# A change to a kernel

A Trainium2 kernel in raw Bass. Each change is traced through the code before it is run; then its result is given, and at the end why.

## The inputs

The reference program's inputs, by name, type and shape:

~~~text
L0_attn_x: float32 [2, 1024, 128]
L0_attn_q_w: float32 [128, 128]
L0_attn_q_b: float32 [128]
L0_attn_k_w: float32 [128, 128]
L0_attn_k_b: float32 [128]
L0_attn_v_w: float32 [128, 128]
L0_attn_v_b: float32 [128]
L0_attn_out_w: float32 [128, 128]
L0_attn_out_b: float32 [128]
L0_attn_proj: float32 [32, 8]
L0_attn_gamma: float32 [128]
L0_attn_beta: float32 [128]
L0_ffn_norm_w: float32 [128]
L0_ffn_wq: float32 [128, 2048]
L0_ffn_keys: float32 [8, 32, 2, 128]
L0_ffn_expert_down: float32 [1024, 128]
L0_ffn_expert_up: float32 [1024, 128]
L1_attn_Wq: float32 [128, 128]
L1_attn_Wk: float32 [128, 128]
L1_attn_Wv: float32 [128, 128]
L1_attn_Wo: float32 [128, 128]
L1_ffn_gate_w: float32 [15, 128]
L1_ffn_fc1_w: float32 [15, 256, 128]
L1_ffn_fc1_b: float32 [15, 256]
L1_ffn_geglu_mult: float32 [15, 128]
L1_ffn_fc2_w: float32 [15, 128, 128]
L1_ffn_fc2_b: float32 [15, 128]
L1_ffn_s_fc1_w: float32 [512, 128]
L1_ffn_s_fc1_b: float32 [512]
L1_ffn_s_geglu_mult: float32 [256]
L1_ffn_s_fc2_w: float32 [128, 256]
L1_ffn_s_fc2_b: float32 [128]
L2_attn_Wq: float32 [2, 128, 128]
L2_attn_Wk: float32 [128, 128]
L2_attn_Wv: float32 [128, 128]
L2_attn_Wo: float32 [128, 256]
L2_ffn_router_weight: float32 [32, 128]
L2_ffn_e_score_bias: float32 [32]
L2_ffn_gate_up_proj: float32 [32, 128, 128]
L2_ffn_down_proj: float32 [32, 128, 64]
L2_ffn_shared_gate_w: float32 [128, 128]
L2_ffn_shared_up_w: float32 [128, 128]
L2_ffn_shared_down_w: float32 [128, 128]
L3_attn_Wq: float32 [128, 1024]
L3_attn_Wk: float32 [128, 1024]
L3_attn_Wv: float32 [128, 1024]
L3_attn_Wg: float32 [128, 1024]
L3_attn_Wa: float32 [128, 16]
L3_attn_ba: float32 [16]
L3_attn_Wo: float32 [1024, 128]
L3_attn_gn_w: float32 [1024]
L3_attn_gn_b: float32 [1024]
L3_ffn_w_gate: float32 [352, 128]
L3_ffn_w_up: float32 [352, 128]
L3_ffn_w_down: float32 [128, 352]
~~~

## The kernel

This version passes the check below. Parts that the changes do not touch are left out, as marked.

~~~python
from contextlib import ExitStack
from itertools import zip_longest
import numpy as np
import concourse.bass as bass
from concourse import mybir
FP32 = mybir.dt.float32
FP32R = mybir.dt.float32r
BF16 = mybir.dt.bfloat16
I32 = mybir.dt.int32
ALU = mybir.AluOpType
ACT = mybir.ActivationFunctionType
AX = mybir.AxisListType
P = 128
B = 2
T = 1024
NT = B * T // P
CT = T // P
GT = 4
# ... lines 19 to 48 left out
""")
COUNTERS = """
    units_in_0 units_in_1 units_in_2 units_in_3 loaded_geglu loaded_swiglu comb_stored
    comb_in_0 comb_in_1 comb_in_2 comb_in_3 comb_in_4
    rows_loaded ro_first_in ro_rest_in loaded set_up f4_loaded f4_cleared f4_scaled f4_rounded f4_turned dh_loaded
    x_in x_in_1 x_in_2 x_in_3
    norm_var_ready norm_std_ready norm_affine
    xn_ready_act xn_ready xn_transposed
    xnT_copied
    stored
"""
class Signal:
    def __init__(self, sem):
        self.sem = sem
        self.base = 1
    def at(self, n):
        return self.base + n
    def passed(self, n):
        self.base += n
class Core:
    def __init__(self, nc, ctx):
# ... lines 70 to 83 left out
        self.measured = False
        self.ident = self.keep("ident", [P, P])
# ... lines 86 to 89 left out
        self.comb_dram = nc.dram_tensor("comb_dram", (PART, B * T), FP32, kind="Internal").ap()
        self.banks = ctx.enter_context(nc.psum_tensor("bank", [P, 8, 512], FP32))
        self.bank = [self.banks[:, i, :] for i in range(8)]
    def keep(self, name, shape, dt=FP32):
        return self.ctx.enter_context(self.nc.sbuf_tensor(name, shape, dt))
    def scratch(self, ctx, name, shape, dt=FP32):
        self.names += 1
        return ctx.enter_context(self.nc.sbuf_tensor(f"{name}_{self.names}", shape, dt))
    def counter(self, name):
        return self.counters[name]
    def x_pieces(self):
        return [self.counter(n) for n in ("x_in", "x_in_1", "x_in_2", "x_in_3")]
    def keep_busy(self, bank, n):
        for _ in range(n):
            self.nc.tensor.matmul(self.bank[bank][:, 0:P], self.ident[:], self.ident[:], start=True, stop=True)
    def load_square_root(self, act):
        self.nc.scalar.activation(self.unused[:], self.ones[:, 0:1], ACT.Sqrt)
def constants(k, x_dram, load=None):
    nc = k.nc
    x_in = k.counter("x_in")
    x_in.base = 0
    with nc.Block() as block:
        @block.sync
        def _(sp):
            for g, piece in enumerate(k.x_pieces()):
                tiles = slice(g * GT, (g + 1) * GT)
                sp.dma_start(k.x[:, tiles, :], x_dram.rearrange("b (c p) d -> p (b c) d", p=P)[:, tiles, :]).then_inc(piece.sem, 16)
            if load is not None:
                load(sp)
        @block.scalar
        def _(act):
            for i, c in enumerate(k.counters[names[0]] for names in k.signals):
                if i % 2 and c is not x_in:
                    act.sem_inc(c.sem, 1)
        @block.vector
        def _(dve):
            for i, c in enumerate(k.counters[names[0]] for names in k.signals):
                if i % 2 == 0 and c is not x_in:
                    dve.sem_inc(c.sem, 1)
        @block.gpsimd
        def _(pool):
            nc.gpsimd.memset(k.ones[:], 1.0)
            nc.gpsimd.drain()
            nc.gpsimd.affine_select(k.ident[:], k.ones[:], pattern=[[1, P]], base=0, channel_multiplier=-1,
                                    compare_op=ALU.is_equal, fill=0.0)
            nc.gpsimd.affine_select(k.causal[:], k.ones[:], pattern=[[1, P]], base=0, channel_multiplier=-1,
                                    compare_op=ALU.is_ge, fill=0.0)
def measure(k, tiles):
    nc = k.nc
    for t in tiles:
        nc.vector.bn_stats(k.stats[:, t, :], k.x[:, t, :])
    nc.vector.drain()
    for t in tiles:
        nc.vector.bn_aggr(k.mv[:, t, :], k.stats[:, t, :])
    nc.vector.drain()
# ... lines 145 to 148 left out
        self.k, self.rms_eps, self.measured = k, rms_eps, k.measured
        k.measured = False
# ... lines 151 to 212 left out
    def passed(self, turn=True, act=NG, dve=NT - NG):
        self.var_ready.passed(self.roots)
        self.std_ready.passed(self.roots)
        self.affine.passed(1)
        self.xn_ready.passed(dve)
        self.xn_ready_act.passed(act)
        self.transposed.passed(NG * turn)
        self.copied.passed(NG * turn)
# ... lines 221 to 224 left out
        block = ctx.enter_context(nc.Block())
        @block.sync
        def _(sp):
            if load is not None:
                load(sp)
        @block.vector
        def _(dve):
            n.vector(dve)
        @block.tensor
        def _(pe):
            if turn:
                n.tensor(pe)
        @block.scalar
        def _(act):
            n.scales(act)
            for g in range(NG if turn else 0):
                n.copy_turned(act, g)
    n.passed(turn)
PK_H, PK_K, PK_TOP = 8, 32, 16
# ... lines 244 to 255 left out
class ProductKeys:
    def __init__(self, k, ctx, x_dram, wqT, keysT, downT, up, norm_w):
        nc = k.nc
        self.simw = k.scratch(ctx, "pk_simw", [P, 2 * PK_H * PK_K])
        self.down = k.scratch(ctx, "pk_down", [P, PK_E])
        self.up = k.scratch(ctx, "pk_up", [P, PK_E // P, P])
        self.pick = k.scratch(ctx, "pk_pick", [P, PK_K, PK_K], FP32R)
        loaded, folded, scaled = k.counter("loaded"), k.counter("pk_folded"), k.counter("pk_scaled")
        rest_loaded = k.counter("rows_loaded")
        self.normed = n_ = Norm(k, ctx, RMS_EPS)
        with ExitStack() as inner:
            wq = k.scratch(inner, "pk_wq", [P, 2 * PK_H, P])
            keys = k.scratch(inner, "pk_keys", [P, 2 * PK_H, PK_K])
            nw = k.scratch(inner, "pk_norm_w", [P, 1])
            def load(sp):
                sp.dma_start(nw[:], norm_w).then_inc(loaded.sem, 16)
                sp.dma_start(wq[:], wqT.rearrange("(h c) d -> c h d", c=P)).then_inc(loaded.sem, 16)
                sp.dma_start(keys[:], keysT).then_inc(loaded.sem, 16)
                sp.dma_start(self.down[:], downT).then_inc(rest_loaded.sem, 16)
                sp.dma_start(self.up[:], up.rearrange("(c p) d -> p c d", p=P)).then_inc(rest_loaded.sem, 16)
            constants(k, x_dram, load)
            block = inner.enter_context(nc.Block())
            @block.scalar
            def _(act):
                n_.scales(act)
            @block.gpsimd
            def _(pool):
                for at in range(0, P, PK_K):
                    rows = slice(at, at + PK_K)
                    own = k.ident[rows, rows].unsqueeze(1 + (at // PK_K + 1) % 2).to_broadcast([PK_K, PK_K, PK_K])
                    nc.gpsimd.tensor_tensor(self.pick[rows, :, :], own, own, ALU.mult)
            @block.tensor
            def _(pe):
                k.keep_busy(1, 24)
                pe.wait_ge(loaded.sem, loaded.at(48))
                for h in range(2 * PK_H):
                    ins = nc.tensor.matmul(k.bank[0][:, h * PK_K:(h + 1) * PK_K], wq[:, h, :], keys[:, h, :],
                                           start=True, stop=True)
                ins.then_inc(folded.sem, 1)
            @block.vector
            def _(dve):
                for g, piece in enumerate(k.x_pieces()):
                    dve.wait_ge(piece.sem, piece.at(16))
                    measure(k, range(g * GT, (g + 1) * GT))
                n_.measured = True
                n_.vector(dve)
                dve.wait_ge(loaded.sem, loaded.at(48))
                dve.wait_ge(folded.sem, folded.at(1))
                nc.vector.tensor_scalar(self.simw[:], k.bank[0][:], nw[:, 0:1], None,
                                        ALU.mult).then_inc(scaled.sem, 1)
                dve.wait_ge(rest_loaded.sem, rest_loaded.at(32))
                nc.vector.tensor_scalar(self.down[:], self.down[:], nw[:, 0:1], None, ALU.mult)
        for piece in k.x_pieces():
            piece.passed(16)
        rest_loaded.passed(32)
        loaded.passed(48)
        folded.passed(1)
        scaled.passed(1)
def product_key_ffn(k, pk, load=None):
    nc = k.nc
# ... lines 316 to 319 left out
    (sim, sim_out, sim_high, sim_low, sim_t, sim_t_out, best_ready, second, cand_ready, sums, sums_out, masked,
     paired, combined, added_out, hidden, gelu, weighted, product, product_out, rest_found,
     least_ready, added, below, last_paired, last_added, last_weighted) = [k.counter(n) for n in names]
# ... lines 323 to 328 left out
        n_ = pk.normed if scaled_before else Norm(k, ctx, RMS_EPS)
# ... lines 330 to 345 left out
        block = ctx.enter_context(nc.Block())
        @block.sync
        def _(sp):
            if load is not None:
                load(sp)
# ... lines 351 to 726 left out
    k.measured = True
# ... lines 728 to 741 left out
PART = P // 2
# ... lines 743 to 757 left out
class ExpertInputs:
# ... lines 759 to 765 left out
        self.loaded = k.counter("loaded_" + m.tag)
# ... lines 767 to 769 left out
    def load(self, sp):
# ... lines 771 to 784 left out
        for sig in self.units_in:
# ... lines 786 to 795 left out
def experts_ffn(k, ew, load_next=None):
# ... lines 797 to 809 left out
     rounded, hidden, down, down_out, turned, added, stored) = [k.counter(n) for n in names]
# ... lines 811 to 823 left out
    with ExitStack() as ctx:
# ... lines 825 to 836 left out
        block = ctx.enter_context(nc.Block())
# ... lines 838 to 846 left out
        def _(sp):
            def store_comb(g):
                sp.wait_ge(comb_out.sem, comb_out.at(g + 1))
                sp.dma_start(k.comb_dram[0:C, group_of(g)], comb_rows[0:C, g % 2, :]).then_inc(stored.sem, 16)
            def spread_comb(i):
                g, u = divmod(i, U)
                if u == 0:
                    sp.wait_ge(stored.sem, stored.at(16 * (g + 1)))
                if i >= COMB_SLOTS:
                    sp.wait_ge(weighted.sem, weighted.at(i - COMB_SLOTS + 1))
                for h in range(m.halves):
                    rows = slice(h * P // m.halves, (h + 1) * P // m.halves)
                    c = u * m.halves + h
                    sp.dma_start(comb[rows, i % COMB_SLOTS, :], k.comb_dram[c:c + 1, group_of(g)]
                                 .to_broadcast([P // m.halves, 512])).then_inc(comb_in[i % COMB_SLOTS].sem, 16)
            store_comb(0)
            for i in range(ALL):
                if i in STORE:
                    store_comb(STORE[i])
                spread_comb(i)
                if i == U // 2 and load_next is not None:
                    load_next(sp)
        @block.gpsimd
        def _(pool):
            def leave_low(u):
                pool.wait_ge(w_high.sem, w_high.at(u + 1))
                nc.gpsimd.tensor_tensor(low[:, u, :], raw[:, u, 0:3 * P], high[:, u, :].bitcast(FP32),
                                        ALU.subtract).then_inc(w_low_pool.sem, 1)
            def split_hidden(i):
                pool.wait_ge(rounded.sem, rounded.at(i + 1))
                nc.gpsimd.tensor_tensor(hid_low[:, i % HB, :], hid[:, i % HB, :], hid_high[:, i % HB, :].bitcast(FP32),
                                        ALU.subtract).then_inc(hidden.sem, 1)
            pool.wait_ge(copied.sem, copied.at(1))
            nc.gpsimd.memset(tok[:], 0.0).then_inc(cleared.sem, 1)
            EARLY = POOL_UNITS // 2
            if new:
                for u in range(EARLY):
                    leave_low(u)
            for i in range(ALL):
                if new and EARLY + i < POOL_UNITS:
                    leave_low(EARLY + i)
                split_hidden(i)
# ... lines 889 to 1206 left out
    for sig in (var_ready, std_ready, affine, cleared):
        sig.passed(1)
    for sig in (logits, shifted, exped):
        sig.passed(2)
    for sig in (xn_ready_act, transposed, copied, x_rounded, x_low_ready, comb_ready, comb_t, comb_out, down_out, turned,
                added):
        sig.passed(NG)
    stored.passed(16 * NG)
    for slot, sig in enumerate(comb_in):
# ... lines 1216 to 1220 left out
    for sig in (gate_done, up_done, gated, product, weighted, rounded, hidden, down):
        sig.passed(ALL)
    k.measured = True
FV_H, FV_D, FV_M = 16, 8, 32
FV_G = P // FV_M
FV_GR = FV_H // FV_G
FV_V = P // FV_G
FV_LN_EPS = 1e-6
def favor_attention(k, a):
# ... lines 1230 to 1237 left out
    H, D, M, G, V, NGR = FV_H, FV_D, FV_M, FV_G, FV_V, FV_GR
    SLOTS = 3
    with ExitStack() as ctx:
        n_ = Norm(k, ctx)
# ... lines 1242 to 1246 left out
        log_scale, own = s("log_scale", [P, 1]), s("own", [P, G])
# ... lines 1248 to 1258 left out
        rows = ((vb, "fv_vb"), (ob, "fv_ob"), (gamma, "fv_gamma"), (beta, "fv_beta"))
        n_loads, n_rows = 16 * len(loads), 16 * len(rows)
        rows_loaded = k.counter("rows_loaded")
        block = ctx.enter_context(nc.Block())
        bank = k.bank
# ... lines 1264 to 1270 left out
        part = lambda h: slice(h * M, (h + 1) * M)
        LAST = CT - 1
        turned = lambda n: n - n // CT
        ENDS = (4, 8, 12, 14, 16)
        BEGINS = (0,) + ENDS[:-1]
        POOLED = len(ENDS) - 1
        @block.sync
        def _(sp):
            for to, name in loads:
                sp.dma_start(to[:], a[name]).then_inc(loaded.sem, 16)
            for to, name in rows:
                sp.dma_start(to[:], a[name].to_broadcast([P, P])).then_inc(rows_loaded.sem, 16)
        @block.gpsimd
        def _(pool):
# ... lines 1285 to 1293 left out
            def finish(i):
                tiles = slice(BEGINS[i], ENDS[i])
# ... lines 1296 to 1607 left out
    k.measured = True
# ... lines 1609 to 1613 left out
    for sig in (var_ready, std_ready, rstd_ready):
        sig.passed(len(ENDS))
    final.passed(POOLED)
    for sig in (v_ps, v_out):
        sig.passed(NG)
    for sig in (proj, squared, maps, features):
        sig.passed(2 * NG)
    for sig in (scores, masked, sums, sums_out, sums_tok, attn, attn_t, attn_t_out, out, res, val_set):
        sig.passed(NT)
    for sig in (k_tok, k_tok_out, state_ps, state_new):
        sig.passed(NT - B)
PO_H, PO_D = 16, 8
PO_EPS = 1e-6
def position_attention(k, a):
# ... lines 1628 to 1630 left out
    loaded, x_t, x_t_out, qkv, qkv_out, prod_ready, weights, weighted, attn_t, attn_t_out, out, added = [
        k.counter(n) for n in names]
    H, D = PO_H, PO_D
# ... lines 1634 to 1636 left out
        n_ = Norm(k, ctx)
# ... lines 1638 to 1643 left out
        block = ctx.enter_context(nc.Block())
        bank = k.bank
# ... lines 1646 to 1652 left out
        def _(sp):
            sp.dma_start(w[:], a["po_w"]).then_inc(loaded.sem, 16)
            sp.dma_start(wo[:], a["po_wo"]).then_inc(loaded.sem, 16)
            sp.dma_start(angle[:], a["po_angle"]).then_inc(loaded.sem, 16)
        @block.gpsimd
        def _(pool):
            def multiply(c):
                pool.wait_ge(qkv_out.sem, qkv_out.at(c + 1))
                if c >= 2:
                    pool.wait_ge(weights.sem, weights.at(c - 1))
                q, key = qk[:, c % QK, :, 0:P], qk[:, c % QK, :, P:2 * P]
                nc.gpsimd.tensor_tensor(prod[:, c % 2], q.unsqueeze(2).to_broadcast([P, B, B, P]),
                                        key.unsqueeze(1).to_broadcast([P, B, B, P]), ALU.mult).then_inc(prod_ready.sem, 1)
            def weigh(c):
                pool.wait_ge(weights.sem, weights.at(c + 1))
                if c >= 2:
                    pool.wait_ge(attn_t.sem, attn_t.at(c - 1))
                nc.gpsimd.tensor_tensor(weighted_v[:, c % 2].rearrange("p a j (h d) -> p a (j h) d", d=D),
                                        sim[:, c % 2].rearrange("p a j h -> p a (j h)").unsqueeze(3)
                                        .to_broadcast([P, B, B * H, D]),
                                        v[:, c % QK].rearrange("p j (h d) -> p (j h) d", d=D).unsqueeze(1)
                                        .to_broadcast([P, B, B * H, D]), ALU.mult).then_inc(weighted.sem, 1)
            for c in range(CT + 1):
                if c < CT:
                    multiply(c)
                if c >= 1:
                    weigh(c - 1)
# ... lines 1680 to 1725 left out
        def _(act):
            def read_x(c):
                act.wait_ge(x_t.sem, x_t.at(c + 1))
                nc.scalar.copy(xT(c), x_ps(c)).then_inc(x_t_out.sem, 1)
            def read(c):
                act.wait_ge(qkv.sem, qkv.at(c + 1))
                if c >= QK:
                    act.wait_ge(weighted.sem, weighted.at(c - QK + 1))
                nc.scalar.activation(qk[:, c % QK], qkv_ps(c)[:, :, 0:2 * P], ACT.Relu)
                nc.scalar.copy(v[:, c % QK], qkv_ps(c)[:, :, 2 * P:3 * P]).then_inc(qkv_out.sem, 1)
            def read_turned(c):
                act.wait_ge(attn_t.sem, attn_t.at(c + 1))
                if c >= 2:
                    act.wait_ge(out.sem, out.at(c - 1))
                nc.scalar.copy(at_T[:, c % 2].rearrange("p b d -> p (b d)"), attn_ps).then_inc(attn_t_out.sem, 1)
            n_.roots_of(act)
            read_x(0)
            read_x(1)
            for c in range(CT + 2):
                if c < CT:
                    read(c)
                if c >= 2:
                    read_turned(c - 2)
                if c + 2 < CT:
                    read_x(c + 2)
# ... lines 1751 to 1790 left out
    n_.passed(turn=False, act=0, dve=NT)
    loaded.passed(48)
    for sig in (x_t, x_t_out, qkv, qkv_out, prod_ready, weights, weighted, attn_t, attn_t_out, out, added):
        sig.passed(CT)
    k.measured = True
RO_H = 2
ROPE_BASE = 10000.0
def rope_attention(k, a, f4):
# ... lines 1799 to 1805 left out
    H, R = RO_H, RO_H + 1
    SCALE = float(P) ** -0.5
    with ExitStack() as ctx:
# ... lines 1809 to 1814 left out
        rot, part = s("rot", [P, R, T]), s("part", [P, 2, 512])
# ... lines 1816 to 1821 left out
        def load(sp):
# ... lines 1823 to 1829 left out
        norm(k, load=load)
        block = ctx.enter_context(nc.Block())
        bank = k.bank
# ... lines 1833 to 1836 left out
        def _(pool):
            f4.clear(pool)
            nc.gpsimd.drain()
            nc.gpsimd.memset(zeros[:], 0.0)
            nc.gpsimd.tensor_copy(ident16[:], k.ident[:])
            nc.gpsimd.drain()
            nc.gpsimd.affine_select(mask16[:], zeros[:], pattern=[[-1, P]], base=0, channel_multiplier=1,
                                    compare_op=ALU.is_ge, fill=-BIG).then_inc(set_up.sem, 1)
            with pool.Fori(0, B) as b:
                pool.wait_ge(v_ps.sem, v_ps.at(b))
                nc.gpsimd.tensor_copy(xb[:], k.xnT[:, bass.ts(b, T)]).then_inc(x_in.sem, 1)
            f4.round(pool)
# ... lines 1849 to 1969 left out
        def _(dve):
            f4.find_scales(dve)
            dve.wait_ge(first_in.sem, first_in.at(32))
            with dve.Fori(0, B) as b:
                n = 0
                for half in range(2):
                    if half == 1:
                        dve.wait_ge(rest_in.sem, rest_in.at(64))
                    cols = slice(half * 512, (half + 1) * 512)
# ... lines 1979 to 2040 left out
    for sig in (x_in, v_ps, v_out):
        sig.passed(B)
    for sig in (proj, turned):
        sig.passed(B * 2 * R)
    for sig in (scores, maxed, exped, probs_t, low_out, summed, normed):
        sig.passed(B * U)
    high_out.passed(B * HIGH)
    for sig in (out_t, out_t_out, out, added):
# ... lines 2049 to 2110 left out
class Fp4Weights:
    def __init__(self, k, ctx, a):
        nc = k.nc
        self.up = k.scratch(ctx, "f4_up", [P, 2, F4_I])
        self.down = k.scratch(ctx, "f4_down", [P, 3, P])
        self.rows = k.scratch(ctx, "f4_rows", [P, 2, 3, P])
        self.cols = k.scratch(ctx, "f4_cols", [P, F4_I])
        self.k, self.dram, self.loaded = k, a, k.counter("f4_loaded")
    def load(self, sp):
# ... lines 2120 to 2128 left out
    def find_scales(self, dve):
        nc, loaded, cleared, scaled = self.k.nc, self.loaded, self.k.counter("f4_cleared"), self.k.counter("f4_scaled")
# ... lines 2131 to 2143 left out
    def round(self, pool):
        nc, scaled, rounded = self.k.nc, self.k.counter("f4_scaled"), self.k.counter("f4_rounded")
# ... lines 2146 to 2170 left out
        for c, (at, n) in enumerate(F4_CHUNKS):
# ... lines 2172 to 2178 left out
        for c, (at, n) in enumerate(F4_CHUNKS):
            nc.scalar.copy(self.down[0:n, c, :], k.bank[2][0:n, c * P:(c + 1) * P])
    def passed(self):
        self.loaded.passed(16 * 7)
        for name, n in (("f4_cleared", 1), ("f4_scaled", 2), ("f4_rounded", 2), ("f4_turned", 1)):
            self.k.counter(name).passed(n)
def fp4_ffn(k, f4, out_dram=None):
    nc, last, stored = k.nc, out_dram is not None, k.counter("stored")
# ... lines 2187 to 2189 left out
        k.counter(n) for n in names]
    S = 2
# ... lines 2192 to 2195 left out
    with ExitStack() as ctx:
        s = lambda name, shape: k.scratch(ctx, "f4_" + name, shape)
        n_ = Norm(k, ctx)
# ... lines 2199 to 2203 left out
        block = ctx.enter_context(nc.Block())
        bank = k.bank
# ... lines 2206 to 2208 left out
        def _(sp):
            if last:
                for i in range(NS):
                    tiles = slice(i * S, (i + 1) * S)
                    sp.wait_ge(added.sem, added.at(i + 1))
                    sp.dma_start(out_dram.rearrange("b (c p) d -> p (b c) d", p=P)[:, tiles, :],
                                 k.x[:, tiles, :]).then_inc(stored.sem, 16)
                sp.wait_ge(stored.sem, stored.at(16 * NS))
# ... lines 2217 to 2391 left out
    k.measured = not last
    n_.passed(turn=False, act=NT - ON_DVE, dve=0)
    for sig in (x_up, x_rounded, x_t, x_copied, x_peaked):
# ... lines 2395 to 2397 left out
    for sig in (h_up, h_t, out, added, h_peaked):
        sig.passed(NS)
    for sig in (products, gated, hidden, h_t_out):
        sig.passed(S * NS)
DE_H, DE_D = 16, 64
DE_PAIRS = DE_H // 2
# ... lines 2404 to 2416 left out
def decay_heads(k, a, x_parts, values, stats):
    nc = k.nc
    D, NP, H = DE_D, DE_PAIRS, DE_H
    NU = NP * NG
# ... lines 2421 to 2423 left out
    (loaded, x_high, x_low, wv_high_ready, wv_low_ready, tables, logits, absolute, soft, alpha_ready, cum, diff, decays,
     cols_ready, rows_ps, rows_act, rows_dve, v_ps, v_act, v_dve, rest_ready) = [k.counter(n) for n in names]
# ... lines 2426 to 2428 left out
    (qk_loaded, w_high_ready, w_low_ready, proj, half, qk_ready, query_decay, scaled, k_tok, k_tok_out, v_decayed, scores,
     exponents, exped, weighted, state_ps, states, o_ps_ready, o_out) = [k.counter(n) for n in names]
    names = ("do_loaded", "do_wg_high", "do_wg_low", "do_moments", "do_means", "do_var", "do_std", "do_gates_ps", "do_gates",
             "do_gated", "do_out", "do_added")
# ... lines 2433 to 2439 stand in the diff
        n_ = Norm(k, ctx)
# ... lines 2441 to 2444 left out
        z, az, ln, la = [s(n, [P, NT * H]) for n in ("z", "az", "ln", "la")]
# ... lines 2446 to 2455 stand in the diff
        kT, qs = s("k", [P, 2, 512]), s("qs", [P, 3, 512])
# ... lines 2457 to 2460 left out
        st = s("states", [P, B, CT, P])
        G = NP * B
# ... lines 2463 to 2472 left out
        block = ctx.enter_context(nc.Block())
        bank = k.bank
        query_ps, key_ps, score_ps, o_ps, state_bank = bank[0], bank[1], bank[2:4], bank[6], bank[7]
# ... lines 2476 to 2479 left out
        place = lambda n: (*divmod(n, NG), GROUPS[n % NG])
        @block.sync
        def _(sp):
            sp.dma_start(wa[:], a["de_wa"]).then_inc(loaded.sem, 16)
            sp.dma_start(ba[:], a["de_ba"].to_broadcast([P, H])).then_inc(loaded.sem, 16)
            sp.dma_start(wv[:], a["de_wv"]).then_inc(loaded.sem, 16)
# ... lines 2486 to 2492 stand in the diff
            sp.dma_start(gn_w, a["de_gn_w"]).then_inc(out_loaded.sem, 16)
            sp.dma_start(gn_b, a["de_gn_b"]).then_inc(out_loaded.sem, 16)
            sp.dma_start(mean_w, a["de_mean"]).then_inc(out_loaded.sem, 16)
            def spread_sums(n):
# ... lines 2497 to 2504 stand in the diff
            for n in range(NU):
                spread_sums(n)
        @block.gpsimd
        def _(pool):
            pool.wait_ge(n_.xn_ready.sem, n_.xn_ready.at(NT - NG))
# ... lines 2510 to 2520 stand in the diff
            def split_weights(p):
                pool.wait_ge(w_high_ready.sem, w_high_ready.at(p + 1))
                nc.gpsimd.tensor_tensor(w_low[:, p % 2, :], w[:, p, :], w_high[:, p % 2, :].bitcast(FP32),
                                        ALU.subtract).then_inc(w_low_ready.sem, 1)
            def decay_values(n):
                p, q, g = place(n)
                if n >= 2:
                    pool.wait_ge(state_ps.sem, state_ps.at(n - 1))
                nc.gpsimd.tensor_tensor(
# ... lines 2530 to 2532 left out
                    ALU.mult).then_inc(v_decayed.sem, 1)
# ... lines 2534 to 2545 left out
            nc.gpsimd.tensor_tensor(wv_low[:], wg, wv_high[:].bitcast(FP32), ALU.subtract).then_inc(wg_low_ready.sem, 1)
        @block.tensor
        def _(pe):
# ... lines 2549 to 2559 left out
            def turn_decays():
                pe.wait_ge(cols_ready.sem, cols_ready.at(1))
# ... lines 2562 to 2566 left out
            def project_values(t):
# ... lines 2568 to 2574 left out
                for c in range(2):
# ... lines 2576 to 2581 left out
                    half_w = slice(c * 512, (c + 1) * 512)
                    multiply_parts(nc, value_banks[m % 3][:], [part[:, tokens] for part in x_parts],
                                   (wv_high[:, half_w], wv_low[:, half_w])).then_inc(v_ps.sem, 1)
            def project_query(n):
                p, q, g = place(n)
# ... lines 2587 to 2593 stand in the diff
                p, q, g = place(n)
                if n >= 1:
                    pe.wait_ge(k_tok_out.sem, k_tok_out.at(n))
                multiply_parts(nc, key_ps[:], (w_high[:, p % 2, P:2 * P], w_low[:, p % 2, P:2 * P]),
                               [part[:, g * 512:(g + 1) * 512] for part in x_parts]).then_inc(proj.sem, 1)
            def turn_keys(n):
                pe.wait_ge(qk_ready.sem, qk_ready.at(2 * n + 2))
# ... lines 2601 to 2611 stand in the diff
                for j in range(GT):
                    at = slice(j * P, (j + 1) * P)
                    for h in range(2):
                        own = slice(h * D, (h + 1) * D)
                        ins = nc.tensor.matmul(score_ps[h][:, at], kT[own, n % 2, at], qf[own, n % 2, at], start=True,
                                               stop=True)
                ins.then_inc(scores.sem, 1)
            def state_sums(n):
                pe.wait_ge(k_tok_out.sem, k_tok_out.at(n + 1))
                pe.wait_ge(v_decayed.sem, v_decayed.at(n + 1))
                if n >= 1:
                    pe.wait_ge(states.sem, states.at(n))
# ... lines 2624 to 2628 left out
                ins.then_inc(state_ps.sem, 1)
            def attend(n):
                p, q, g = place(n)
                if n >= 1:
                    pe.wait_ge(o_out.sem, o_out.at(n))
                pe.wait_ge(scaled.sem, scaled.at(n + 1))
                pe.wait_ge(states.sem, states.at(n + 1))
# ... lines 2636 to 2645 left out
                ins.then_inc(o_ps_ready.sem, 1)
            def project_gates(m):
# ... lines 2648 to 2651 left out
                multiply_parts(nc, gates_banks[m % AHEAD][:], (wv_high[:, pairs], wv_low[:, pairs]),
                               [part[:, g * 512:(g + 1) * 512] for part in x_parts]).then_inc(gates_ps.sem, 1)
# ... lines 2654 to 2666 left out
            for t in range(NT):
                project_values(t)
                if t == 4:
                    sum_logs()
                if t == 11:
# ... lines 2672 to 2682 stand in the diff
                if n + 1 < NU:
                    project_query(n + 1)
                    project_key(n + 1)
                score(n)
# ... lines 2687 to 2693 stand in the diff
                    project_gates(0)
                    pe.wait_ge(k_tok_out.sem, k_tok_out.at(NU))
# ... lines 2696 to 2698 left out
            attend(NU - 1)
            pe.wait_ge(weighted.sem, weighted.at(2 * NU))
# ... lines 2701 to 2711 left out
        def _(act):
# ... lines 2713 to 2717 left out
            def round_weights(p):
                if p >= 2:
                    act.wait_ge(proj.sem, proj.at(2 * NG * (p - 1)))
                nc.scalar.copy(w_high[:, p % 2, :], w[:, p, :]).then_inc(w_high_ready.sem, 1)
# ... lines 2722 to 2725 left out
            def read_keys(n):
                act.wait_ge(k_tok.sem, k_tok.at(n + 1))
# ... lines 2728 to 2742 left out
            def read_attention(n):
                p, q, g = place(n)
                act.wait_ge(o_ps_ready.sem, o_ps_ready.at(n + 1))
                nc.scalar.copy(values[:, p, g * 512:(g + 1) * 512], o_ps[:]).then_inc(o_out.sem, 1)
# ... lines 2747 to 2753 left out
            nc.scalar.copy(wv_high[:], wv[:]).then_inc(wv_high_ready.sem, 1)
            for g in range(NG):
                act.wait_ge(n_.transposed.sem, n_.transposed.at(g + 1))
                nc.scalar.copy(x_parts[0][:, g * 512:(g + 1) * 512], bank[g][:]).then_inc(x_high.sem, 1)
# ... lines 2758 to 2766 left out
            nc.scalar.activation(flat(expcum), flat(ncum), ACT.Exp, scale=-1.0).then_inc(decays.sem, 1)
# ... lines 2768 to 2771 left out
            for h in range(2):
                own = slice(h * D, (h + 1) * D)
                ins = nc.scalar.activation(total[own, :, :], totals[own, :, :, h], ACT.Exp)
# ... lines 2775 to 2778 left out
            for m in range(10, 2 * NT, 2):
                read_values(m)
# ... lines 2781 to 2788 stand in the diff
                if n + 1 < NU:
                    tanh_half(n + 1)
                decay_scores(n)
                if n + 1 < NU:
# ... lines 2793 to 2797 left out
                if n == NU - NG:
                    act.wait_ge(out_loaded.sem, out_loaded.at(80))
                    nc.scalar.copy(wv_high[:], wg).then_inc(wg_high_ready.sem, 1)
            act.wait_ge(weighted.sem, weighted.at(2 * NU - 2))
# ... lines 2802 to 2804 left out
            act.wait_ge(weighted.sem, weighted.at(2 * NU))
# ... lines 2806 to 2813 left out
        def _(dve):
# ... lines 2815 to 2820 left out
            def silu(n):
                for i, ps in enumerate((query_ps, key_ps)):
                    dve.wait_ge(half.sem, half.at(2 * n + i + 1))
# ... lines 2824 to 2831 stand in the diff
                dve.wait_ge(exped.sem, exped.at(2 * n + h + 1))
                nc.vector.tensor_tensor(pr[:, n % 2, h, :], score_ps[h][:], ex[:, n % 2, h, :], ALU.mult).then_inc(weighted.sem, 1)
            def step_states(n):
                p, q, g = place(n)
                b = g // 2
                dve.wait_ge(state_ps.sem, state_ps.at(n + 1))
# ... lines 2838 to 2846 left out
                ins.then_inc(states.sem, 1)
            def measure_heads(n):
                p, q, g = place(n)
                dve.wait_ge(o_out.sem, o_out.at(n + 1))
# ... lines 2851 to 2899 left out
            for g in range(NG):
                part = slice(g * 512, (g + 1) * 512)
                dve.wait_ge(x_high.sem, x_high.at(g + 1))
                dve.wait_ge(n_.copied.sem, n_.copied.at(g + 1))
                nc.vector.tensor_tensor(x_parts[1][:, part], bank[g][:], x_parts[0][:, part].bitcast(FP32),
                                        ALU.subtract).then_inc(x_low.sem, 1)
# ... lines 2906 to 2917 left out
            nc.vector.scalar_tensor_tensor(la[:], z[:], -1.0, ln[:], op0=ALU.mult, op1=ALU.subtract).then_inc(alpha_ready.sem, 1)
# ... lines 2919 to 2922 left out
            dve.wait_ge(tables.sem, tables.at(1))
            nc.vector.tensor_copy(cols[:, :, CUM], by_tile(gate_bank[:, 0:NT * H]))
            nc.vector.drain()
            nc.vector.tensor_tensor(flat(rest), gate_bank[:, NT * H:2 * NT * H], flat(ncum), ALU.add).then_inc(diff.sem, 2)
# ... lines 2927 to 2936 stand in the diff
                read_values(m)
# ... lines 2938 to 2945 stand in the diff
                if n + 1 < NU:
# ... lines 2947 to 2950 left out
                if n + 1 < NU:
# ... lines 2952 to 2962 left out
    k.measured = True
# ... lines 2964 to 2967 left out
    for sig in (wg_high_ready, wg_low_ready, moments, means, var_ready, std_ready):
        sig.passed(1)
    added.passed(NG)
    for sig in (gates_ps, gates, gated, out):
        sig.passed(NG * NP)
    for sig in (x_high, x_low, rows_ps):
        sig.passed(NG)
    for sig in (wv_high_ready, wv_low_ready, logits, absolute, soft, alpha_ready, cum, cols_ready, rest_ready):
# ... lines 2976 to 2985 stand in the diff
        sig.passed(NT)
# ... lines 2987 to 2993 stand in the diff
def program(nc, a, out):
# ... lines 2995 to 3019 left out
def lay_out(inputs):
# ... lines 3021 to 3032 left out
    mult = np.concatenate([f["L1_ffn_geglu_mult"], f["L1_ffn_s_geglu_mult"].reshape(2, P)])
# ... lines 3034 to 3041 left out
    up = np.concatenate([gu[:, :, 1].reshape(16, P, P), f["L2_ffn_shared_up_w"][None]])
# ... lines 3043 to 3090 left out
~~~

## The check

Each version is built for the chip and then run in the instruction-level simulator with its race detector on. The run must end, and the outputs must be finite and agree with the reference within bounds. A version can fail by a data race, a semaphore race, a deadlock, NaN or inf, wrong values, a read of memory that it has not written, or a refusal by the build. The simulator fills memory that was never written with NaN and refuses most reads of bytes that still belong to an earlier tile.

## Change 1, to the kernel above

~~~diff
--- before.py
+++ after.py
@@ -2433,7 +2433,7 @@
     (out_loaded, wg_high_ready, wg_low_ready, moments, means, var_ready, std_ready, gates_ps, gates, gated, out,
      added) = [k.counter(n) for n in names]
     GROUPS = (0, 2, 1, 3)
-    CUM, _, DEC_HIGH, DEC_LOW = [slice(i * H, (i + 1) * H) for i in range(4)]
+    CUM, DEC = slice(0, H), slice(H, 2 * H)
     SPREAD = 3
     stored, spread = k.counter("comb_stored"), [k.counter(n) for n in COMB_IN[:SPREAD]]
     with ExitStack() as ctx:
@@ -2446,10 +2446,9 @@
         ncum, rest, expcum = [s(n, [P, NT, H]) for n in ("ncum", "rest", "expcum")]
         total = s("total", [P, NT, NP])
         cols = s("cols", [P, NT, P])
-        rows = s("rows", [P, NT * P], FP32R)
-        pick_queries = s("pick_queries", [P, H, D], FP32R)
         cum_of = s("cum_of", [P, SPREAD, 2, 512])
-        cum_rows = cum_of[0:H].rearrange("p a h n -> p (a h n)")[:, 0:NT * P]
+        decay_of = s("decay_of", [P, SPREAD, 512])
+        sum_rows = cum_of[0:2 * H].rearrange("p a h n -> p (a h n)")[:, 0:NT * P]
         w = s("w", [P, NP, 2 * P])
         w_high, w_low = s("w_high", [P, 2, 2 * P], FP32R), s("w_low", [P, 2, 2 * P], FP32R)
         th, qf = s("th", [P, 2, 512]), s("qf", [P, 2, 512])
@@ -2486,7 +2485,7 @@
             sp.dma_start(w[:], a["de_w"]).then_inc(qk_loaded.sem, 16)
             sp.wait_ge(rows_act.sem, rows_act.at(2))
             sp.wait_ge(rows_dve.sem, rows_dve.at(2))
-            sp.dma_start(k.comb_dram[0:H, :], cum_rows).then_inc(stored.sem, 16)
+            sp.dma_start(k.comb_dram[0:2 * H, :], sum_rows).then_inc(stored.sem, 16)
             sp.wait_ge(rows_ps.sem, rows_ps.at(NG))
             sp.dma_start(wg, a["de_wg"]).then_inc(out_loaded.sem, 16)
             sp.dma_start(wo, a["de_wo"].rearrange("(c p) d -> p c d", p=P)).then_inc(out_loaded.sem, 16)
@@ -2497,8 +2496,12 @@
                 p, q, g = place(n)
                 if n >= SPREAD:
                     sp.wait_ge(exped.sem, exped.at(2 * (n - SPREAD + 1)))
+                    sp.wait_ge(scaled.sem, scaled.at(n - SPREAD + 1))
                 for h in range(2):
                     head = 2 * p + h
+                    sp.dma_start(decay_of[h * D:(h + 1) * D, n % SPREAD, :],
+                                 k.comb_dram[H + head:H + head + 1, g * 512:(g + 1) * 512]
+                                 .to_broadcast([D, 512])).then_inc(spread[n % SPREAD].sem, 16)
                     sp.dma_start(cum_of[:, n % SPREAD, h, :], k.comb_dram[head:head + 1, g * 512:(g + 1) * 512]
                                  .to_broadcast([P, 512])).then_inc(spread[n % SPREAD].sem, 16)
             sp.wait_ge(stored.sem, stored.at(16))
@@ -2510,11 +2513,8 @@
             nc.gpsimd.memset(cols[:], 0.0).then_inc(tables.sem, 1)
             pool.wait_ge(wv_high_ready.sem, wv_high_ready.at(1))
             nc.gpsimd.tensor_tensor(wv_low[:], wv[:], wv_high[:].bitcast(FP32), ALU.subtract).then_inc(wv_low_ready.sem, 1)
-            column = lambda part, n: k.ident[:, part].unsqueeze(2).to_broadcast([P, H, n])
-            nc.gpsimd.tensor_tensor(pick_queries[:], column(DEC_HIGH, D), column(DEC_LOW, D),
-                                    ALU.add).then_inc(tables.sem, 1)
             def mask_sums(n):
-                pool.wait_ge(spread[n % SPREAD].sem, spread[n % SPREAD].at(32 * (n // SPREAD + 1)))
+                pool.wait_ge(spread[n % SPREAD].sem, spread[n % SPREAD].at(64 * (n // SPREAD + 1)))
                 both = cum_of[:, n % SPREAD].rearrange("p h (g n) -> p (h g) n", n=P)
                 nc.gpsimd.affine_select(both, both, pattern=[[0, 2 * GT], [1, P]], base=0, channel_multiplier=-1,
                                         compare_op=ALU.is_ge, fill=-BIG).then_inc(exponents.sem, 1)
@@ -2587,7 +2587,7 @@
                 if q == 0:
                     pe.wait_ge(w_low_ready.sem, w_low_ready.at(p + 1))
                 if n >= 1:
-                    pe.wait_ge(scaled.sem, scaled.at(n))
+                    pe.wait_ge(qk_ready.sem, qk_ready.at(2 * n - 1))
                 multiply_parts(nc, query_ps[:], (w_high[:, p % 2, 0:P], w_low[:, p % 2, 0:P]),
                                [part[:, g * 512:(g + 1) * 512] for part in x_parts]).then_inc(proj.sem, 1)
             def project_key(n):
@@ -2601,11 +2601,6 @@
                 for j in range(GT):
                     ins = nc.tensor.transpose(key_ps[:, j * P:(j + 1) * P], kT[:, n % 2, j * P:(j + 1) * P], k.ident[:])
                 ins.then_inc(k_tok.sem, 1)
-            def spread_query_decay(n):
-                p, q, g = place(n)
-                pe.wait_ge(qk_ready.sem, qk_ready.at(2 * n + 1))
-                nc.tensor.matmul(query_ps[:], pick_queries[:, 2 * p:2 * p + 2, :].rearrange("p h d -> p (h d)"),
-                                 rows[:, g * 512:(g + 1) * 512], start=True, stop=True).then_inc(query_decay.sem, 1)
             def score(n):
                 if n >= 1:
                     pe.wait_ge(weighted.sem, weighted.at(2 * n))
@@ -2672,11 +2667,10 @@
                     turn_decays()
             pe.wait_ge(rows_act.sem, rows_act.at(2))
             pe.wait_ge(rows_dve.sem, rows_dve.at(2))
-            pe.wait_ge(tables.sem, tables.at(3))
+            pe.wait_ge(tables.sem, tables.at(2))
             project_query(0)
             project_key(0)
             turn_keys(0)
-            spread_query_decay(0)
             pe.wait_ge(v_act.sem, v_act.at(NT))
             pe.wait_ge(v_dve.sem, v_dve.at(NT))
             for n in range(NU):
@@ -2687,7 +2681,6 @@
                 state_sums(n)
                 if n + 1 < NU:
                     turn_keys(n + 1)
-                    spread_query_decay(n + 1)
                 if n + 1 == NU:
                     pe.wait_ge(wg_low_ready.sem, wg_low_ready.at(1))
                     pe.wait_ge(scaled.sem, scaled.at(NU))
@@ -2781,8 +2774,7 @@
                 if m in (24, 26):
                     i = (m - 24) // 2
                     act.wait_ge(rows_ps.sem, rows_ps.at(i + 1))
-                    nc.scalar.copy(cum_rows[:, i * 512:(i + 1) * 512], bank[i][0:H, :])
-                    nc.scalar.copy(rows[:, i * 512:(i + 1) * 512], bank[i][:]).then_inc(rows_act.sem, 1)
+                    nc.scalar.copy(sum_rows[:, i * 512:(i + 1) * 512], bank[i][0:2 * H, :]).then_inc(rows_act.sem, 1)
             tanh_half(0)
             read_keys(0)
             for n in range(NU):
@@ -2824,8 +2816,9 @@
                     nc.vector.scalar_tensor_tensor((qf, kT)[i][:, n % 2, :], th[:, i, :], 1.0, ps[:], op0=ALU.add,
                                                    op1=ALU.mult).then_inc(qk_ready.sem, 1)
             def scale_queries(n):
-                dve.wait_ge(query_decay.sem, query_decay.at(n + 1))
-                nc.vector.tensor_tensor(qs[:, n % 3, :], qf[:, n % 2, :], query_ps[:], ALU.mult).then_inc(scaled.sem, 1)
+                dve.wait_ge(spread[n % SPREAD].sem, spread[n % SPREAD].at(64 * (n // SPREAD + 1)))
+                nc.vector.tensor_tensor(qs[:, n % 3, :], qf[:, n % 2, :], decay_of[:, n % SPREAD, :],
+                                        ALU.mult).then_inc(scaled.sem, 1)
             def weigh(n, h):
                 if h == 0:
                     dve.wait_ge(scores.sem, scores.at(n + 1))
@@ -2927,10 +2920,7 @@
             read_values(9)
             read_values(11)
             dve.wait_ge(decays.sem, decays.at(1))
-            nc.vector.tensor_copy(cols[:, :, DEC_HIGH].bitcast(FP32R), expcum[:])
-            nc.vector.drain()
-            nc.vector.tensor_tensor(cols[:, :, DEC_LOW].bitcast(FP32R), expcum[:], cols[:, :, DEC_HIGH],
-                                    ALU.subtract).then_inc(cols_ready.sem, 1)
+            nc.vector.tensor_copy(cols[:, :, DEC], expcum[:]).then_inc(cols_ready.sem, 1)
             dve.wait_ge(decays.sem, decays.at(2))
             nc.vector.memset(state_bank[:], 0.0).then_inc(tables.sem, 1)
             for m in range(13, 2 * NT, 2):
@@ -2938,8 +2928,7 @@
                 if m in (25, 27):
                     i = 2 + (m - 25) // 2
                     dve.wait_ge(rows_ps.sem, rows_ps.at(i + 1))
-                    nc.vector.tensor_copy(cum_rows[:, i * 512:(i + 1) * 512], bank[i][0:H, :])
-                    nc.vector.tensor_copy(rows[:, i * 512:(i + 1) * 512], bank[i][:]).then_inc(rows_dve.sem, 1)
+                    nc.vector.tensor_copy(sum_rows[:, i * 512:(i + 1) * 512], bank[i][0:2 * H, :]).then_inc(rows_dve.sem, 1)
             silu(0)
             scale_queries(0)
             for n in range(NU):
@@ -2976,10 +2965,10 @@
         sig.passed(1)
     for sig in (decays, rows_act, rows_dve):
         sig.passed(2)
-    tables.passed(3)
+    tables.passed(2)
     stored.passed(16)
     for i, sig in enumerate(spread):
-        sig.passed(32 * len(range(i, NU, SPREAD)))
+        sig.passed(64 * len(range(i, NU, SPREAD)))
     diff.passed(3)
     v_ps.passed(2 * NT)
     for sig in (v_act, v_dve):
@@ -2987,7 +2976,7 @@
     for sig in (w_high_ready, w_low_ready):
         sig.passed(NP)
     exponents.passed(NU)
-    for sig in (query_decay, scaled, k_tok, k_tok_out, v_decayed, scores, state_ps, states, o_ps_ready, o_out):
+    for sig in (scaled, k_tok, k_tok_out, v_decayed, scores, state_ps, states, o_ps_ready, o_out):
         sig.passed(NU)
     for sig in (proj, half, qk_ready, exped, weighted):
         sig.passed(2 * NU)
~~~

### Trace

1. The hunks, in order.
 - Column slices: `DEC_HIGH`, `DEC_LOW` become `DEC = slice(H, 2 * H)`, columns 16..31 of `cols`.
 - Buffers: `rows` and `pick_queries` go; `decay_of` [128, 3, 512] comes; `cum_rows` (16 partitions) becomes `sum_rows` (32 partitions of `cum_of`).
 - SP: stores 32 rows to `comb_dram`; `spread_sums` gains a `scaled` wait and two DMAs per unit on `spread[n % 3]`.
 - Pool: `pick_queries` work and one `tables` increment go; the `mask_sums` threshold moves from 32 to 64.
 - PE: `project_query` waits on `qk_ready` instead of `scaled`; `spread_query_decay` goes; `tables` wait 3 becomes 2.
 - ACT and DVE: one copy into `sum_rows` replaces two; `scale_queries` waits on `spread` and reads `decay_of`; DVE writes `cols[:, :, DEC]` in one copy.
 - Totals: `tables` 2, `spread` 64 per unit, `query_decay` dropped.

2. Space per partition. `rows` held 16*128*4 = 8192 bytes and `pick_queries` 16*64*4 = 4096. `decay_of` takes 3*512*4 = 6144. The sum falls by 6144 bytes, so no shortage arises here.

3. Shape of `sum_rows`. `cum_of[0:32]` flattens to 3*2*512 = 3072 columns, cut to NT*P = 2048. `bank[i][0:32, :]` is 32x512. `comb_dram` is (PART, B*T) = (64, 2048), so rows 0:32 fit, and the DMA shapes are both 32x2048. Start partitions are 0 on both sides.

4. Does the row content match? `cols` is [tile, column], `CUM` at 0..15, now `DEC` at 16..31. The turn puts column j on partition j of `bank[i]`, so partition 16+head holds the decay of that head. The DMA reads `H + head`, with head = 2p+h at most 15, row at most 31. The old `DEC_HIGH` was columns 32..47, and `pick_queries` took identity columns of that range, which agrees with the transposed layout. The old query multiplier on partition h*64..h*64+63 was head 2p+h; the new destination `decay_of[h * D:(h + 1) * D]` is the same. The fp32 value replaces a high/low pair; whether the turn in `turn_decays` keeps fp32 cannot be read (lines 2562 to 2566), but `CUM` already travels through it as plain fp32, and cum accuracy sufficed. Values agree.

5. Unused columns of `cols`: the Pool memset to 0.0 covers all, with `tables` increment 1. The DVE line `dve.wait_ge(tables.sem, tables.at(1))` precedes the `CUM` copy, and the `DEC` copy is later on DVE. `cols_ready` increments on the `DEC` copy. Is the earlier `CUM` copy complete by then? A `nc.vector.drain()` follows it directly, so yes. `pe.wait_ge(cols_ready.sem, cols_ready.at(1))` covers both.

6. The semaphore `tables`: formerly memset (Pool), `pick_queries` (Pool), `state_bank` memset (DVE), total 3. Now Pool 1, DVE 1. DVE's increment comes after its own wait for `tables.at(1)`, so the `at(1)` wait is met only by Pool's memset. The PE `at(2)` wait needs both. Other printed waits on `tables` are none; the total `tables.passed(2)` agrees.

7. Store path. SP waits `rows_act.at(2)` and `rows_dve.at(2)`. ACT does i = 0, 1 and DVE i = 2, 3, each copy carrying one increment. All four 512-column parts are therefore written before the store reads them. Previously the first of two ACT copies had no increment of its own; now each does.

8. Overwriting of `cum_of` by the spreads: `sp.wait_ge(stored.sem, stored.at(16))` stands before the loop `for n in range(NU)`, so the store has finished reading, and DRAM holds the rows before any spread reads them. The store's 32 partitions against old 16 changes no count: a DMA adds 16 in all, as the Trainium skill's DMA page says.

9. `spread` counts. NU = 8*4 = 32. Unit n adds 4 DMAs of 16 = 64 to slot n%3. Unit 0 ends slot 0 at 64, unit 3 at 128, unit 30 at 704. Waits ask 64*(n//3+1): 64, 128, 704. Can increments of unit n+3 help a wait for unit n? Unit n+3's DMAs are issued after `exped.at(2*(n+1))`, which follows `mask_sums(n)`, which waited for unit n's full 64. They are also issued after `scaled.at(n+1)`, incremented by `scale_queries(n)` after its own wait. Both waiters are thus past before further increments. Finals: slots 0 and 1 have 11 units (704), slot 2 has 10 (640), as `64 * len(range(i, NU, SPREAD))` gives.

10. `decay_of` reuse. SP for n = 3 waits `scaled.at(1)`, the completion of `scale_queries(0)`, before writing slot 0. For n = 31 it waits `scaled.at(29)`, the completion of unit 28. The indices match. The `cum_of` guard is unchanged.

11. Query bank. `project_query(n)` writes `query_ps`. Its readers were `tanh_half` on ACT, `silu` on DVE (i = 0), and the removed scale. The new wait is `qk_ready.at(2n-1)`; for n = 1 it is at(1), the silu of the query for unit 0. For n = 31 it is at(61) = 2*30+1. `silu` i = 0 waits `half.at(2n+1)`, which is ACT's read of `query_ps`, so ACT too is finished. This closes the bank collision question for those readers.

12. What else did the wait `scaled.at(n)` cover? `qf[:, n % 2]` is written by `silu(n)` on DVE and read by `scale_queries(n-2)` on DVE and by `score(n-2)` on PE. `silu(n)` waits `half`, from ACT's `tanh_half(n)`, which waits `proj`. Previously `proj` for n implied `scaled.at(n)`; now it implies `qk_ready.at(2n-1)`. For the DVE read by `scale_queries(n-2)`: it precedes `silu(n)` by two units in DVE order, and the completion is seen through the chain `qk_ready.at(2n-1)`, incremented by `silu(n-1)`. Does completion of `silu(n-1)` imply `scale_queries(n-2)` is complete? The printed prologue is `silu(0)`, `scale_queries(0)`, and later DVE work follows. The skill calls VectorE a strict FIFO whose next op starts after the pipe empties, so the completion of `silu(n-1)` implies that of the older `scale_queries(n-2)`.

13. `score(n-2)` reading `qf`: `project_query(n)` sits after `score(n-2)` on PE, as the loop `project_query(n + 1)`, `project_key(n + 1)`, `score(n)` shows. The matmuls complete in program order, so `proj` for n follows `score(n-2)`.

14. `qs[:, n % 3]` is written by `scale_queries(n)` and read by `attend(n-3)`. Formerly `scale_queries(n)` waited on `query_decay(n)`, incremented on PE by `spread_query_decay(n)`, which followed earlier PE work including `attend(n-3)`. That ordering has been removed. What now orders `scale_queries(n)` after `attend(n-3)`? DVE itself runs `silu(n)` before it, and that waits `half.at(2n+2)`, fed by `proj` of `project_key(n)`. In the PE loop at trip n-1, `project_key(n)` is issued. The tail `attend(NU - 1)` after the loop indicates that trip m attends m-1, so `attend(n-3)` is in trip n-2, before `project_key(n)`. PE order and the `proj` to `half` chain close it. The `silu`-before-`scale_queries` order is printed for 0; the later order lies in 2947 to 2950 and 2952 to 2962, but `qf` could not be right otherwise.

15. Read-after-write: `scale_queries` reads `qf` written by `silu` on the same engine. Formerly the wait `query_decay.at(n+1)` came after PE's `qk_ready.at(2*n+1)`, so DVE's own write was confirmed through PE. Now `spread` carries no relation to `silu(n)`. For n = 0 the printed code is `silu(0)` then `scale_queries(0)`. `silu` is a loop of i = 0 (writes `qf`) and i = 1 (writes `kT`), so one DVE op, preceded by a `half` wait, stands between. Is that ordered for the race detector? The Trainium skill's VectorE page says one intervening DVE op removes the stale read on silicon, yet also that a same-engine read-after-write is treated as needing a semaphore. No drain or `qk_ready` wait appears in the printed `scale_queries`: its first line is the `spread` wait, then the op.

16. Can another chain confirm the `qf` write? The i = 1 branch waits `half.at(2n+2)`, which depends on `project_key(n)` and ACT, neither of which waits on `qk_ready.at(2n+1)`: `project_key(n)` waits `k_tok_out.at(n)`, an earlier unit. For n = 0 the spread DMAs depend on `rows_act`, `rows_dve` and `stored`, all before `silu(0)`. So nothing carries back the completion of the `qf` write. The suspicion stays open for `silu(0)` and `scale_queries(0)`, adjacent in printed lines on every schedule. The passing code drains between dependent DVE ops (`measure`, and the old `DEC_HIGH` pair), which agrees with a detector that demands it.

17. Deadlock: SP's `scaled.at(n-2)` wait for unit n needs `scale_queries(n-3)`, which needs spread n-3 and `silu`. No cycle appears. The operands are legal: three SBUF fp32 tensors starting at partition 0.

18. Weighing: counts, rows, slots and bank reuse close. The one open access is the DVE read of `qf[:, 0, :]` in `scale_queries(0)` after the write in `silu(0)`, whose round trip through PE left with `query_decay`. The forecast is a data race, with doubt because one op stands between.

Verdict before the run: it fails with a data race (chance of passing: 34 in 100).

### Result

The version failed with a data race.

~~~text
RaceCondition: Single-core race (core 0)
READ(dh_qf_282) without proper synchronization with prior op WRITE(dh_qf_282) which is DVE instruction #3458, but this READ is only synchronized with DVE instructions through #3455.
Prior Instruction I-25962 : DVE TensorScalarPtr wait:S[pk_rest__or__fv_rstd__or__dh_half]>=71 out=[dt.float32@dh_qf_282_set:[[1024, 128], [1, 512]]] in=[dt.float32@dh_th_281_set:[[1024, 128], [1, 512]], 1, dt.float32@bank_set:[[4096, 128], [1, 512]]] op0=AluOpType.add reverse0=False op1=AluOpType.mult reverse1=False apply_transpose=False is_tensor_scalar_addr=False is_scalar_tensor_tensor=True is_tensor_tensor_scan=False negate_second_output=False  update:S[pk_least__or__fv_final__or__dh_qk]++1
Current Instruction I-25966 : DVE TensorTensor wait:S[comb_in_0]>=1409 out=[dt.float32@dh_qs_284_set:[[1536, 128], [1, 512]]] in=[dt.float32@dh_qf_282_set:[[1024, 128], [1, 512]], dt.float32@dh_decay_of_277_set:[[1536, 128], [1, 512]]] op=AluOpType.mult  update:S[pk_below__or__dh_scaled]++1
~~~

## Trying a fix

Steps 15 and 16 found it: the unconfirmed WRITE is `silu`'s I-25962 (DVE #3458, `qf`), the READ is `scale_queries`' I-25966, whose `comb_in_0` >= 1409 wait leaves it at #3455. A DVE wait on `qk_ready` must replace PE's lost round trip.

~~~diff
--- before.py
+++ after.py
@@ -2817,4 +2817,5 @@
                                                    op1=ALU.mult).then_inc(qk_ready.sem, 1)
             def scale_queries(n):
+                dve.wait_ge(qk_ready.sem, qk_ready.at(2 * n + 1))
                 dve.wait_ge(spread[n % SPREAD].sem, spread[n % SPREAD].at(64 * (n // SPREAD + 1)))
                 nc.vector.tensor_tensor(qs[:, n % 3, :], qf[:, n % 2, :], decay_of[:, n % SPREAD, :],
~~~

`silu(n)` raises `qk_ready` to `at(2 * n + 1)` with its `qf` write, so the new wait confirms exactly that write for every unit. The later `kT` increment comes from the same engine after the counted one, so it should not race, and no new wait cycle arises while `silu(n)` precedes `scale_queries(n)`. No total changes. What remains is a second fault behind the first, such as `qs` reuse or the turn of `DEC` in left-out lines. Chance of passing: 87 in 100.

The patched version passed the check.

The run confirms that the wait on `qk_ready` orders the `qf` read and that no hidden fault shows in the check; the patched version was not run on a chip. That `silu(n)` comes before `scale_queries(n)` on DVE is printed only for n = 0 and lies in left-out lines for the other units; the pass shows that the new wait does not deadlock there. It cures the fault and keeps the change, giving up only overlap of the scaling with an unfinished `qf` write. The cause's "must replace" is too strong: an `nc.vector.drain()` before the read, as in `measure`, would also supply the order.

## Why change 1 failed

The rule is in the message: a same-engine read needs its prior write synchronized, and program order does not suffice. The Trainium skill's VectorE page likewise says that the automatic pipeline flush does not make a same-engine read-after-write safe. Before the change, the `query_decay` wait carried the write's completion back to DVE by way of PE.

On a chip (not run), that page reports that one intervening DVE op removes the stale read, and the `kT` write of `silu` stands between; so likely only the checker objects, though the page also says AWS's compiler wants a semaphore there.

The trace in hindsight. The trace's forecast of a data race was right, and steps 15 and 16 decided it. The message settles the doubt of step 15 whether one op between is enough for the detector: it is not. Step 12 says too flatly that the next VectorE op starts after the pipe empties, since the VectorE page adds that a next op that is not held starts earlier; the verdict does not rest on it. Step 9 (the `exped` chain), step 12 (later DVE order), step 14 (`tanh_half` and the loop's `attend`) and step 16 (ACT's waits) rested partly on left-out lines. The patched version keeps all of those lines and passed, so no fault in them showed in the check.

To carry over. When a cross-engine wait is replaced by one on another semaphore, check whether the old wait also confirmed the engine's own earlier write, and whether a drain or semaphore still does so before the read.
